# A change to a kernel

A Trainium2 kernel in raw Bass. Each change is traced through the code before it is run; then its result is given, and at the end why.

## The inputs

From the reference program:

~~~python
kernel_name = 'mk_xattn_seq_d1_seqx_r4_c247e5'
~~~

The reference program's inputs, by name, type and shape:

~~~text
x: float32 [64, 128, 512]
ctx_2048: float32 [64, 128, 512]
L0_xattn_ln1_w: float32 [512]
L0_xattn_ln1_b: float32 [512]
L0_xattn_ln2_w: float32 [512]
L0_xattn_ln2_b: float32 [512]
L0_xattn_maa_x: float32 [512]
L0_xattn_maa_w: float32 [512]
L0_xattn_maa_k: float32 [512]
L0_xattn_maa_v: float32 [512]
L0_xattn_maa_r: float32 [512]
L0_xattn_maa_g: float32 [512]
L0_xattn_maa_w1: float32 [512, 160]
L0_xattn_maa_w2: float32 [5, 32, 512]
L0_xattn_time_decay: float32 [512]
L0_xattn_decay_w1: float32 [512, 64]
L0_xattn_decay_w2: float32 [64, 512]
L0_xattn_faaaa: float32 [32, 16, 1]
L0_xattn_Wr: float32 [512, 512]
L0_xattn_Wk: float32 [512, 512]
L0_xattn_Wv: float32 [512, 512]
L0_xattn_Wg: float32 [512, 512]
L0_xattn_Wo: float32 [512, 512]
L0_xattn_gn_w: float32 [512]
L0_xattn_gn_b: float32 [512]
L0_xattn_fmaa_k: float32 [512]
L0_xattn_fmaa_r: float32 [512]
L0_xattn_fWk: float32 [512, 512]
L0_xattn_fWr: float32 [512, 512]
L0_xattn_fWv: float32 [512, 512]
~~~

## The kernel

This version passes the check below. Parts that the changes do not touch are left out, as marked.

~~~python
from contextlib import ExitStack
import concourse.bass as bass
from concourse import mybir
F32 = mybir.dt.float32
F32R = mybir.dt.float32r
ALU = mybir.AluOpType
ACT = mybir.ActivationFunctionType
P = 128
GB = 4
T = GB * P
CT = 4
C = CT * P
S = 16
HT = P // S
DM, DD = 32, 64
EPS = 1e-5
NF = 5
BANKS = 3
STEPS = CT * S
RING = 4
PRING = 3
LAG = 4
VECS = ["ln1_w", "ln1_b", "ln2_w", "ln2_b", "maa_x", "maa_w", "maa_k", "maa_v", "maa_r", "maa_g",
        "time_decay", "faaaa", "gn_w", "gn_b", "fmaa_k", "fmaa_r"]
MATS = ["Wr", "Wk", "Wv", "Wg", "Wo", "fWk", "fWr", "fWv"]
ORDER = [0, 2, 1, 4, 3]
ROUTE_T, ROUTE_V, PICK = 4 * 5 * DM, 2 * 3 * 64, 64
SELS = ["ident", "gather", "headsum", "center", "headmean"]
def beside_scan(c):
    if c + 1 < CT:
        return [f"proj2_{c + 1}", f"proj1_{c + 1}", None, f"proj3_{c + 1}"]
    return ["proj4_0", "proj4_1", None, "proj4_2"]
def after_quarter(c, quarter):
    return {0: [f"bonus_{c}"], 1: [f"center_{c - 1}"] if c else [],
            2: ([f"route_v{c + 1}_{h}" for h in range(2)] if c + 1 < CT else []) + ([f"var_{c - 1}"] if c else []),
            3: []}[quarter]
def general_uses():
    ours, ahead = [], []
    def now(*us):
        ours.extend(us)
    def nxt(*us):
        ours.extend(us)
        ahead.extend(us)
    for c in range(CT):
        for quarter, name in enumerate(beside_scan(c)):
            now(*([name] if name else []), *after_quarter(c, quarter))
    now("proj4_3", "center_3", "var_3")
    nxt("state", *[f"tr1_{c}" for c in range(CT)], "lora0", "lora1")
# ... lines 49 to 68 left out
    by_dve = ("bonus", "value", "proj4")
    return ours, ahead, {u: "dve" if u.startswith(by_dve) else "act" for u in ours}
def rwkv_kernel(nc, x, ctx_in, vecs, mats, maa_w1, maa_w2, decay_w1, decay_w2, sels, routes, out):
    NB = x.shape[0]
    NG = NB // GB
# ... lines 74 to 76 left out
    with ExitStack() as ctx:
        def sb(name, shape, dt=F32):
            return ctx.enter_context(nc.sbuf_tensor(name, shape, dt))
        def sem(name):
            return ctx.enter_context(nc.semaphore(name))
        vec = sb("vec", [P, len(VECS), CT])
        mat = {n: sb("m_" + n, [P, CT, C]) for n in MATS}
        w1 = sb("w1", [P, CT, NF * DM])
        w2 = sb("w2", [P, NF, C], F32R)
        dw1 = sb("dw1", [P, CT, DD])
        dw2 = sb("dw2", [P, C])
        sel = {n: sb("s_" + n, [P, P]) for n in SELS}
        spread = sb("spread", [P, 64, S], F32R)
        route_t = sb("route_t", [P, 4, 5 * DM], F32R)
        route_v = sb("route_v", [P, 2, 3 * 64], F32R)
        eps = sb("eps", [P, 1])
        spare = sb("spare", [P, 1])
        warm = sb("warm", [P, 1])
        x1 = sb("x1", [P, GB, C])
        st_cols = sb("st_cols", [P, CT, 2, GB])
        s0 = sb("s0", [P, GB, CT, S])
        stats = sb("stats", [P, 2, GB, 6])
        mv = sb("mv", [P, 2, GB, 2])
        lnv = sb("lnv", [P, 2, GB])
        rstd = sb("rstd", [P, 2, GB])
        xa = sb("xa", [P, CT, GB, P + 1])
        sx = sb("sx", [P, CT, T])
        buf = [sb(f"buf{i}", [P, CT, T]) for i in range(4)]
        xn = [buf[1], buf[0]]
        xxx = buf[1]
        mixed_in = [buf[0], buf[1], buf[2], buf[3], buf[0]]
        xk2, xr2 = buf[2], buf[3]
        bon = xa[:, :, :, :].rearrange("p c b l -> p (c b l)")[:, 0:T]
        rs = sb("rs", [P, T])
        th1 = rs
        dl = rs
        y_sb = sb("y_sb", [P, T])
        th0 = y_sb
        stage = [b[:, :, :].rearrange("p c t -> p (c t)") for b in buf[2:4]]
        w_sh = sb("w_sh", [P, CT, GB, P])
        x_in = w_sh[:, :, :, :].rearrange("p c b l -> p c (b l)")
        k_pad = sb("k_pad", [P, 2, GB, P + 1])
        v_pad = sb("v_pad", [P, 2, GB, P + 1])
        parts = sb("parts", [P, 2, T], F32R)
        routed = sb("routed", [P, 4, T], F32R)
        st_rows = v_pad[:, 0, :, 1:P + 1]
        r_sb = sb("r_sb", [P, CT, GB, P])
        kk = r_sb[:, :, :, :].rearrange("p c b l -> p c (b l)")
        yg = sb("yg", [P, CT, GB, P + 1])
        states = sb("states", [P, RING, GB, P])
        mixt = states[:, :, :, :].rearrange("p r b l -> p r (b l)")
# ... lines 128 to 132 left out
        bank = [ctx.enter_context(nc.psum_tensor(f"gen{i}", [P, T], F32)) for i in range(BANKS)]
        vb = [ctx.enter_context(nc.psum_tensor(f"vb{i}", [P, GB, P], F32)) for i in range(RING)]
        y_ps = ctx.enter_context(nc.psum_tensor("y_ps", [P, T], F32))
# ... lines 136 to 155 left out
        doubled = sem("doubled")
        part_high, part_low = sem("part_high"), sem("part_low")
        bcast, s0_put, kv, scanned, prodded, summed = (
            sem(n) for n in ("bcast", "s0_put", "kv", "scanned", "prodded", "summed"))
        bonus_in = sem("bonus_in")
        y_done = sem("y_done")
        squared = sem("squared")
        rooted = sem("rooted")
        z_done = sem("z_done")
        gate_done = sem("gate_done")
        wo_filled = sem("wo_filled")
# ... lines 167 to 173 left out
        def v_(name, c):
            return vec[:, VECS.index(name), c:c + 1]
        def at(g, count, n):
            return g * count + n
        def reuse(g, count, n, depth):
            return g * count + max(n + 1 - depth, 0)
        def wait_if(eng, s, value):
            if not (isinstance(value, int) and value <= 0):
                eng.wait_ge(s, value)
        def general_count(g, name, counted):
            ahead = [u for u in counted if u in ahead_names]
            if name in ahead_names:
                if isinstance(g, int) and g == 0:
                    return ahead.index(name) + 1
                g = g - 1
            return g * len(counted) + len(ahead) + counted.index(name) + 1
        def wait_filled(eng, g, name):
            eng.wait_ge(filled, general_count(g, name, names))
        def wait_drained(eng, g, name):
            eng.wait_ge(drained[who[name]], general_count(g, name, users[who[name]]))
        def mix_count(g, f, c):
            return at(g, NF * CT, ORDER.index(f) * CT + c + 1)
        def gbank(name):
            return bank[order[name] % BANKS]
        shifted_view = [xa[:, c, :, 0:P] for c in range(CT)]
        token_view = [xa[:, c, :, 1:P + 1] for c in range(CT)]
        shifted_view2 = [yg[:, c, :, 0:P] for c in range(CT)]
        token_view2 = [yg[:, c, :, 1:P + 1] for c in range(CT)]
        def b3(ap):
            return ap.rearrange("p (b l) -> p b l", b=GB)
        @block.sync
        def _(sp):
            def load_x(g, b):
                sp.dma_start(x_in[:, b, :], x[bass.ds(g * GB + b, 1)].rearrange("b l c -> (b l) c")).then_inc(
                    x_landed[b], 16)
            def load_state(g):
                for j in range(2):
                    sp.dma_start(st_rows[j * GB:(j + 1) * GB], ctx_in[bass.ds(g * GB, GB), j, :].rearrange(
                        "b (c n) -> b c n", c=CT)).then_inc(st_landed, 16)
            def load_s0(g):
                wait_if(sp, s0_put, at(g, STEPS, 0))
                for b in range(GB):
                    sp.dma_start(s0[:, b, :, :], ctx_in[bass.ds(g * GB + b, 1), 2:2 + S, :].rearrange(
                        "b (ct hp) (hl s t) -> (b hp hl s) ct t", ct=CT, hl=2, t=S)).then_inc(s0_landed, 16)
            def load_residual(g):
                wait_if(sp, stored, at(g, 16 * GB, 0))
                sp.dma_start(x1[:, :, :], x[bass.ds(g * GB, GB)].rearrange("b l c -> l b c")).then_inc(res_landed, 16)
            def store(g):
                for b in range(GB):
                    sp.wait_ge(gated, at(g, GB, b + 1))
                    sp.dma_start(out[bass.ds(g * GB + b, 1)].rearrange("b l c -> (b l) c"),
                                 x1[:, b, :]).then_inc(stored, 16)
# ... lines 226 to 228 left out
            load_state(0)
            sp.dma_start(sel["ident"][:, :], sels["ident"]).then_inc(ident_in, 16)
            sp.dma_start(vec[:, :, :], vecs).then_inc(vec_in, 16)
            sp.dma_start(stage[0], maa_w2[:, 0:4 * C]).then_inc(stage_in, 16)
            sp.dma_start(stage[1][:, 0:C], maa_w2[:, 4 * C:5 * C]).then_inc(stage_in, 16)
            sp.dma_start(stage[1][:, C:C + ROUTE_T + ROUTE_V + PICK], routes).then_inc(stage_in, 16)
            for i, group in enumerate([
                    [(w1[:, :, :], maa_w1), (dw1[:, :, :], decay_w1), (dw2[:, :], decay_w2)],
                    [(mat[n][:, :, :], mats[n]) for n in ("Wv", "Wk", "Wr")],
                    [(sel[n][:, :], sels[n]) for n in SELS[1:]],
                    [(mat[n][:, :, :], mats[n]) for n in ("Wg", "Wo", "fWk", "fWr", "fWv")]]):
                for dst, src in group:
# ... lines 241 to 244 left out
            def after(g, last):
                nxt = g if last else g + 1
                for b in range(GB):
                    sp.wait_ge(scanned, at(g, STEPS, (b + 1) * S))
                    if b == 2:
                        load_state(nxt)
                    load_x(nxt, b)
                if not last:
                    load_s0(g + 1)
                store(g)
                if not last:
                    load_residual(g + 1)
# ... lines 257 to 262 left out
        def _(pe):
            def claim(g, name):
                same = [u for u in names if order[u] % BANKS == order[name] % BANKS]
                same_ahead = [u for u in same if u in ahead_names]
                n = same.index(name)
                if name in ahead_names and isinstance(g, int) and g == 0:
                    n = same_ahead.index(name)
                    if n:
                        wait_drained(pe, 0, same_ahead[n - 1])
                    return
                it = g - 1 if name in ahead_names else g
                if n == 0 and isinstance(it, int) and it == 0:
                    wait_drained(pe, 0, same_ahead[-1])
                    return
                it = it if n else it - 1
                wait_drained(pe, it + 1 if same[n - 1] in ahead_names else it, same[n - 1])
            def product(g, name, pairs, rows=P, ready=None):
                claim(g, name)
                for k, (lhsT, rhs) in enumerate(pairs):
                    if ready:
                        ready(k)
                    ins = pe.matmul(gbank(name)[0:rows, :], lhsT, rhs, start=(k == 0), stop=(k == len(pairs) - 1))
                ins.then_inc(filled, 1)
            def turn(g, name, srcs):
                claim(g, name)
                for n, src in enumerate(srcs):
                    ins = pe.transpose(gbank(name)[:, n * P:(n + 1) * P], src, sel["ident"][:, :])
                ins.then_inc(filled, 1)
            def route_ranks(g, f):
                pe.wait_ge(part_low, at(g, 2 + CT, 1 if f < 4 else 2))
                product(g, f"route_t{f}", [(route_t[:, f % 4, 0:P], parts[:, 0, :]),
                                           (route_t[:, f % 4, DM:DM + P], parts[:, 1, :])])
            def route_half(g, c, h):
                pe.wait_ge(part_low, at(g, 2 + CT, 3 + c))
                product(g, f"route_v{c}_{h}", [(route_v[:, h, 64:64 + P], parts[:, 0, :]),
                                               (route_v[:, h, 0:P], parts[:, 1, :])])
            def mix(g, f, half):
                wait_drained(pe, g, f"route_t{f}")
                for c in (2 * half, 2 * half + 1):
                    if f != ORDER[0]:
                        pe.wait_ge(mix_drained, mix_count(g, ORDER[ORDER.index(f) - 1], c))
                    pe.matmul(vb[c][:, :, :], w2[:, f, c * P:(c + 1) * P], b3(routed[:, f % 4, :]), start=True,
                              stop=True).then_inc(mix_filled, 1)
            def mixed_ready(g, f, k):
                pe.wait_ge(mixed[k % 2], at(g, NF * CT // 2, ORDER.index(f) * CT // 2 + k // 2 + 1))
            def proj_operands(name):
                f, c = int(name[4]), int(name[6])
                m = mat[{1: "Wk", 2: "Wv", 3: "Wr", 4: "Wg"}[f]]
                return [(m[:, k, c * P:(c + 1) * P], mixed_in[f][:, k, :]) for k in range(CT)]
            def turn_state(g):
                pe.wait_ge(st_landed, at(g, 32, 32))
                turn(g, "state", [st_rows[:, c, :] for c in range(CT)])
            def front(g):
                pe.wait_ge(normed[0], at(g, GB, GB))
                for c in range(CT):
                    turn(g, f"tr1_{c}", [xn[0][:, b, c * P:(c + 1) * P] for b in range(GB)])
            def scan_bcast(g, m):
                c, j = m // S, m % S
                t = 4 * (j % 4) + j // 4
                if j == 0:
                    wait_drained(pe, g, f"route_v{c}_1")
                wait_if(pe, scanned, reuse(g, STEPS, m, RING))
                ins = pe.matmul(vb[m % RING][:, :, :],
                                spread[:, t % 8 * HT:(t % 8 + 1) * HT, :].rearrange("p h s -> p (h s)"),
                                b3(routed[:, 2 * (c % 2) + t // 8, :]), start=True, stop=True)
                ins.then_inc(bcast, 1)
            def scan_sum(g, m):
                c, i, q = m // S, m % S // 4, m % 4
                if m % S == 0:
                    wait_if(pe, y_done, at(g, CT, c))
                pe.wait_ge(prodded, at(g, STEPS, m + 1))
                pe.matmul(y_ps[32 * q:32 * q + 32, :], sel["gather"][:, 32 * i:32 * i + 32],
                          prods[:, m % PRING, :], start=(i == 0), stop=(i == 3)).then_inc(summed, 1)
            def center(g, c):
                pe.wait_ge(y_done, at(g, CT, c + 1))
                product(g, f"center_{c}", [(sel["center"][:, :], y_sb[:, :])])
            def variance(g, c):
                pe.wait_ge(squared, at(g, CT, c + 1))
                product(g, f"var_{c}", [(sel["headmean"][:, :], ysq)])
            def wo(g, b, k):
                wait_drained(pe, g, f"proj4_{k}")
                ins = pe.matmul(vb[b][:, :, :].rearrange("p b l -> p (b l)"), yg[:, k, b, 1:P + 1],
                                mat["Wo"][:, k, :], start=(k == 0), stop=(k == CT - 1))
                if k == CT - 1:
                    ins.then_inc(wo_filled, 1)
            def turn_second(g):
                for b in range(GB):
                    pe.wait_ge(normed[1], at(g, GB, b + 1))
                    for c in range(CT):
                        ins = pe.transpose(vb[c][:, b, :], xn[1][:, b, c * P:(c + 1) * P], sel["ident"][:, :])
                        if b == GB - 1:
                            ins.then_inc(turned2, 1)
            def key(g, c):
                product(g, f"key_{c}", [(mat["fWk"][:, k, c * P:(c + 1) * P], xk2[:, k, :]) for k in range(CT)],
                        ready=lambda k: pe.wait_ge(xk2_ready, at(g, CT, k + 1)) if c == 0 else None)
            def recept(g, b):
                if b == 0:
                    pe.wait_ge(xr2_ready, at(g, CT, CT))
                product(g, f"recept_{b}", [(xr2[:, k, b * P:(b + 1) * P], mat["fWr"][:, k, :]) for k in range(CT)])
            def value(g, b):
                if b == 0:
                    wait_drained(pe, g, "key_3")
                product(g, f"value_{b}", [(kk[:, k, b * P:(b + 1) * P], mat["fWv"][:, k, :]) for k in range(CT)])
            def decay(g, c):
                product(g, f"proj0_{c}", [(dw2[:, c * P:(c + 1) * P], dl[:, :])])
            def ahead(g, before=None):
                def prev(work, n):
                    if before is not None:
                        work(before, n)
                product(g, "lora0", [(w1[:, k, 0:P], xxx[:, k, :]) for k in range(CT)],
                        ready=lambda k: pe.wait_ge(mixed_x, at(g, CT, k + 1)))
                product(g, "lora1", [(w1[:, k, P:P + DM], xxx[:, k, :]) for k in range(CT)], DM)
                prev(key, 0)
                route_ranks(g, 0)
                prev(key, 1)
                route_ranks(g, 2)
                mix(g, 0, 0)
                prev(key, 2)
                mix(g, 0, 1)
                prev(key, 3)
                route_ranks(g, 1)
                prev(recept, 0)
                route_ranks(g, 3)
                mix(g, 2, 0)
                prev(value, 0)
                mix(g, 2, 1)
                product(g, "decay_in", [(dw1[:, k, :], mixed_in[0][:, k, :]) for k in range(CT)], DD,
                        ready=lambda k: mixed_ready(g, 0, k))
                prev(recept, 1)
                route_ranks(g, 4)
                mix(g, 1, 0)
                prev(value, 1)
                mix(g, 1, 1)
                if before is None:
                    pe.wait_ge(w_in[1], 16 * 3)
                product(g, "proj2_0", proj_operands("proj2_0"), ready=lambda k: mixed_ready(g, 2, k))
                prev(recept, 2)
                mix(g, 4, 0)
                prev(value, 2)
                mix(g, 4, 1)
                route_half(g, 0, 0)
                prev(recept, 3)
                route_half(g, 0, 1)
                wait_drained(pe, g, "decay_in")
                decay(g, 0)
                mix(g, 3, 0)
                prev(value, 3)
                decay(g, 1)
                mix(g, 3, 1)
                decay(g, 2)
                product(g, "proj1_0", proj_operands("proj1_0"), ready=lambda k: mixed_ready(g, 1, k))
                decay(g, 3)
                product(g, "proj3_0", proj_operands("proj3_0"), ready=lambda k: mixed_ready(g, 3, k))
            def group(g, first=False):
                if first:
                    pe.wait_ge(w_in[2], 16 * (len(SELS) - 1))
                    pe.wait_ge(w_in[3], 16 * 5)
                for m in range(STEPS + LAG):
# ... lines 421 to 424 left out
                    if name:
# ... lines 426 to 431 left out
                        if k == CT - 1:
                            ins.then_inc(filled, 1)
                    if m >= LAG:
                        scan_sum(g, m - LAG)
# ... lines 436 to 440 left out
                    if j == 7 and c >= 1:
                        center(g, c - 1)
                    if j == 11 and c + 1 < CT:
                        route_half(g, c + 1, 0)
                        route_half(g, c + 1, 1)
                    if j == 11 and c >= 1:
                        variance(g, c - 1)
                wo(g, 0, 0)
                wo(g, 0, 1)
                center(g, CT - 1)
                wo(g, 1, 0)
                wo(g, 1, 1)
# ... lines 453 to 475 left out
        def _(act):
            act.wait_ge(vec_in, 16)
            act.wait_ge(preset, 5)
            def take_ln(g, n):
                act.wait_ge(stat[n], at(g, 2 * GB, 2 * GB))
                act.activation(lnv[:, n, :], mv[:, n, :, 1], ACT.Ln, bias=eps[:, :]).then_inc(lnv_done[n], 1)
            def take_rstd(g, n):
                act.wait_ge(lnv_done[n], at(g, 1, 1))
                act.activation(rstd[:, n, :], lnv[:, n, :], ACT.Exp, scale=-0.5).then_inc(rstd_done[n], 1)
            def load_ln_table():
                act.activation(warm[:, :], eps[:, :], ACT.Ln)
            def move(g, name, dst, func=ACT.Copy, rows=P):
                wait_filled(act, g, name)
                src = gbank(name)[0:rows, :]
                act.activation(dst, b3(src) if len(dst.shape) == 3 else src, func).then_inc(drained["act"], 1)
            def take_state(g):
                wait_filled(act, g, "state")
                act.activation(st_cols[:, :, :, :].rearrange("p c j b -> p c (j b)"),
                               gbank("state")[:, :].rearrange("p (c n) -> p c n", c=CT)[:, :, 0:2 * GB],
                               ACT.Copy).then_inc(drained["act"], 1)
                wait_drained(act, g, "state")
                act.activation(xa[:, :, :, 0], st_cols[:, :, 1, :], ACT.Copy).then_inc(edge[0], 1)
            def first_norm(g):
                for c in range(CT):
                    wait_filled(act, g, f"tr1_{c}")
                    act.activation(token_view[c], b3(gbank(f"tr1_{c}")[:, :]), ACT.Identity, bias=v_("ln1_b", c),
                                   scale=v_("ln1_w", c)).then_inc(drained["act"], 1)
            def second_norm(g):
                for c in range(CT):
                    act.wait_ge(turned2, at(g, CT, c + 1))
                    act.activation(token_view2[c], vb[c][:, :, :], ACT.Identity, bias=v_("ln2_b", c),
                                   scale=v_("ln2_w", c)).then_inc(xc_done, 1)
            def take_v(g, c):
                if c >= 2:
                    wait_drained(act, g, f"bonus_{c - 2}")
                move(g, f"proj2_{c}", v_pad[:, c % 2, :, 1:P + 1])
                wait_drained(act, g, f"proj2_{c}")
                wait_filled(act, g, f"route_v{c - 1}_1" if c else "route_t4")
                act.activation(b3(parts[:, 0, :]), v_pad[:, c % 2, :, 0:P], ACT.Copy).then_inc(part_high, 1)
            def take_routed(g, c):
                for h in range(2):
                    move(g, f"route_v{c}_{h}", routed[:, 2 * (c % 2) + h, :])
            def silu(g, c):
                name = f"proj4_{c}"
                wait_filled(act, g, name)
                act.activation(gbank(name)[:, :], gbank(name)[:, :], ACT.Silu).then_inc(gate_done, 1)
            def center_square(g, c):
                name = f"center_{c}"
                wait_filled(act, g, name)
                act.activation(ysq, gbank(name)[:, :], ACT.Square).then_inc(squared, 1)
                act.activation(y_sb[:, :], gbank(name)[:, :], ACT.Copy).then_inc(drained["act"], 1)
            def take_ln_var(g, c):
                name = f"var_{c}"
                wait_filled(act, g, name)
                act.activation(gbank(name)[:, :], gbank(name)[:, :], ACT.Ln, bias=eps[:, :]).then_inc(rooted, 1)
            def inverse_root(g, c):
                name = f"var_{c}"
                act.wait_ge(rooted, at(g, CT, c + 1))
                act.activation(rs[:, :], gbank(name)[:, :], ACT.Exp, scale=-0.5).then_inc(drained["act"], 1)
            def key(g, c):
                name = f"key_{c}"
                wait_filled(act, g, name)
                act.activation(gbank(name)[:, :], gbank(name)[:, :], ACT.Relu).then_inc(relu_done, 1)
                act.wait_ge(relu_done, at(g, CT, c + 1))
                act.activation(kk[:, c, :], gbank(name)[:, :], ACT.Square).then_inc(drained["act"], 1)
            def recept(g, b):
                if b >= 2:
                    act.wait_ge(gated, at(g, GB, b - 1))
                move(g, f"recept_{b}", rr[:, b % 2], ACT.Sigmoid)
            def decay(g, c):
                name = f"proj0_{c}"
                wait_filled(act, g, name)
                act.activation(gbank(name)[:, :], gbank(name)[:, :], ACT.Exp,
                               bias=v_("time_decay", c)).then_inc(doubled, 1)
                act.wait_ge(doubled, at(g, CT, c + 1))
                act.activation(w_sh[:, c, :, 1:P], b3(gbank(name)[:, :])[:, :, 0:P - 1], ACT.Exp,
                               scale=-1.0).then_inc(drained["act"], 1)
            def ahead(g, before=None):
                def prev(work, n):
                    if before is not None:
                        work(before, n)
                move(g, "lora0", th0[:, :], ACT.Tanh)
                wait_drained(act, g, "lora0")
                act.activation(parts[:, 0, :], th0[:, :], ACT.Copy).then_inc(part_high, 1)
                move(g, "lora1", th1[0:DM, :], ACT.Tanh, DM)
                prev(key, 0)
                move(g, "route_t0", routed[:, 0, :])
                prev(key, 1)
                move(g, "route_t2", routed[:, 2, :])
                prev(key, 2)
                prev(key, 3)
                move(g, "route_t1", routed[:, 1, :])
                prev(recept, 0)
                move(g, "route_t3", routed[:, 3, :])
                wait_filled(act, g, "route_t3")
                act.activation(parts[0:DM, 0, :], th1[0:DM, :], ACT.Copy).then_inc(part_high, 1)
                act.wait_ge(part_low, at(g, 2 + CT, 2))
                move(g, "decay_in", dl[0:DD, :], ACT.Tanh, DD)
                prev(recept, 1)
                move(g, "route_t4", routed[:, 0, :])
                take_v(g, 0)
                prev(recept, 2)
                move(g, "route_v0_0", routed[:, 0, :])
                prev(recept, 3)
                move(g, "route_v0_1", routed[:, 1, :])
                decay(g, 0)
                decay(g, 1)
                decay(g, 2)
                if before is not None:
                    act.wait_ge(gated, at(before, GB, GB - 1))
                move(g, "proj1_0", k_pad[:, 0, :, 1:P + 1])
                decay(g, 3)
                move(g, "proj3_0", r_sb[:, 0, :, :])
            def group(g):
                act.wait_ge(s0_landed, at(g, 16 * GB, 16 * GB))
                for m in range(STEPS):
                    c, j = m // S, m % S
                    act.wait_ge(bcast, at(g, STEPS, m + 1))
                    act.activation(vb[m % RING][:, :, 0], s0[:, :, c, 4 * (j % 4) + j // 4],
                                   ACT.Copy).then_inc(s0_put, 1)
                    if j == 3 and c + 1 < CT:
                        take_v(g, c + 1)
                    if j == 3 and c == CT - 1:
                        silu(g, 0)
                    if j == 7 and c == CT - 1:
                        silu(g, 1)
                    if j == 8 and c >= 1:
                        center_square(g, c - 1)
                    if j == 11 and c + 1 < CT:
                        take_routed(g, c + 1)
                    if j == 7 and c + 1 < CT:
                        if c + 1 >= 2:
                            act.wait_ge(kv, at(g, STEPS, c * S))
                        move(g, f"proj1_{c + 1}", k_pad[:, (c + 1) % 2, :, 1:P + 1])
                    if j == 12 and c >= 1:
                        take_ln_var(g, c - 1)
                    if j == 14 and c >= 1:
                        inverse_root(g, c - 1)
                    if j == 15:
                        if c + 1 < CT:
                            move(g, f"proj3_{c + 1}", r_sb[:, c + 1, :, :])
                        else:
                            silu(g, 2)
                silu(g, 3)
                center_square(g, CT - 1)
                load_ln_table()
                take_ln_var(g, CT - 1)
                take_ln(g + 1, 0)
                inverse_root(g, CT - 1)
                take_rstd(g + 1, 0)
                load_ln_table()
                act.activation(yg[:, :, :, 0], st_cols[:, :, 0, :], ACT.Copy).then_inc(edge[1], 1)
                act.wait_ge(edge[1], at(g, 1, 1))
                take_state(g + 1)
                first_norm(g + 1)
                take_ln(g, 1)
                take_rstd(g, 1)
                second_norm(g)
                ahead(g + 1, g)
            take_ln(0, 0)
            take_rstd(0, 0)
            take_state(0)
            first_norm(0)
# ... lines 639 to 643 left out
        def _(dve):
            dve.memset(v_pad[:, :, :, :], 0.0).then_inc(preset, 1)
            dve.memset(eps[:, :], EPS).then_inc(preset, 1)
            dve.memset(k_pad[:, :, :, 0], 1.0).then_inc(preset, 1)
# ... lines 648 to 651 left out
            def convert():
# ... lines 653 to 663 left out
                for dst, src in w2_pieces:
                    dve.tensor_tensor(dst[64:P], src[64:P], dst[64:P].bitcast(F32), ALU.subtract).then_inc(converted, 1)
            def statistics(n, rows, b):
                dve.bn_stats(stats[:, n, b, :], rows[:, b, :]).then_inc(stat[n], 1)
            def aggregate(g, n):
                dve.wait_ge(stat[n], at(g, 2 * GB, GB))
                dve.memset(spare[:, :], 0.0)
                for b in range(GB):
                    dve.bn_aggr(mv[:, n, b, :], stats[:, n, b, :]).then_inc(stat[n], 1)
            def normalise(g, n, rows):
                dve.wait_ge(rstd_done[n], at(g, 1, 1))
                for b in range(GB):
                    dve.tensor_scalar(xn[n][:, b, :], rows[:, b, :], mv[:, n, b, 0:1], rstd[:, n, b:b + 1],
                                      ALU.subtract, ALU.mult).then_inc(normed[n], 1)
            def first_statistics(g, b):
                dve.wait_ge(x_landed[b], at(g, 16, 16))
                statistics(0, x_in, b)
            def first_normalise(g):
                normalise(g, 0, x_in)
                dve.wait_ge(normed[0], at(g, GB, GB))
                dve.memset(w_sh[:, :, :, 0], 0.0).then_inc(zeroed, 1)
            def mix_x(g, c):
                if c == 0:
                    wait_filled(dve, g, f"tr1_{CT - 1}")
                dve.wait_ge(shifted, at(g, CT, c + 1))
                dve.scalar_tensor_tensor(out=b3(xxx[:, c, :]), in0=b3(sx[:, c, :]), scalar=v_("maa_x", c),
                                         in1=token_view[c], op0=ALU.mult, op1=ALU.add).then_inc(mixed_x, 1)
            def mix(g, f, half):
                name = ("maa_w", "maa_k", "maa_v", "maa_r", "maa_g")[f]
                for c in (2 * half, 2 * half + 1):
                    dve.wait_ge(mix_filled, mix_count(g, f, c))
                    if f == ORDER[0] and c == 0:
                        wait_if(dve, xr2_ready, at(g, CT, 0))
                    wait_if(dve, mixed[c % 2], reuse(g, NF * 2, ORDER.index(f) * 2 + c // 2, 2))
                    dve.scalar_tensor_tensor(out=mixt[:, c, :], in0=vb[c][:, :, :].rearrange("p b l -> p (b l)"),
                                             scalar=v_(name, c), in1=sx[:, c, :], op0=ALU.add,
                                             op1=ALU.mult).then_inc(mix_drained, 1)
                c = 2 * half + 1
                dve.wait_ge(mix_drained, mix_count(g, f, c))
                dve.tensor_tensor(b3(mixed_in[f][:, c, :]), b3(mixt[:, c, :]), token_view[c],
                                  ALU.add).then_inc(mixed[1], 1)
            def rest(g, n, rows, whole):
                dve.wait_ge(part_high, at(g, 2 + CT, n + 1))
                dst, high = parts[0:rows, 1, :], parts[0:rows, 0, :].bitcast(F32)
                if len(whole.shape) == 3:
                    dst, high = b3(dst), b3(high)
                dve.tensor_tensor(dst, whole, high, ALU.subtract).then_inc(part_low, 1)
            def take_y(g, c):
                dve.wait_ge(summed, at(g, STEPS, (c + 1) * S))
                dve.tensor_tensor(y_sb[:, :], y_ps[:, :], bon, ALU.add).then_inc(y_done, 1)
            def scale_y(g, c):
                wait_drained(dve, g, f"var_{c}")
                wait_drained(dve, g, f"center_{c}")
                dve.scalar_tensor_tensor(out=token_view2[c], in0=b3(y_sb[:, :]), scalar=v_("gn_w", c),
                                         in1=b3(rs[:, :]), op0=ALU.mult, op1=ALU.mult).then_inc(z_done, 1)
            def gate_y(g, c):
                dve.wait_ge(z_done, at(g, CT, c + 1))
                dve.wait_ge(gate_done, at(g, CT, c + 1))
                dve.scalar_tensor_tensor(out=token_view2[c], in0=token_view2[c], scalar=v_("gn_b", c),
                                         in1=b3(gbank(f"proj4_{c}")[:, :]), op0=ALU.add,
                                         op1=ALU.mult).then_inc(drained["dve"], 1)
            def residual(g, b):
                dve.wait_ge(wo_filled, at(g, GB, b + 1))
                dve.tensor_tensor(x1[:, b, :], vb[b][:, :, :].rearrange("p b l -> p (b l)"), x1[:, b, :],
                                  ALU.add).then_inc(residual_done, 1)
                dve.wait_ge(residual_done, at(g, GB, b + 1))
            def mix_key(g, c):
                dve.wait_ge(xc_done, at(g, CT, c + 1))
                dve.tensor_tensor(b3(sx2[:, c, :]), shifted_view2[c], token_view2[c],
                                  ALU.subtract).then_inc(shifted2, 1)
                dve.wait_ge(shifted2, at(g, CT, c + 1))
                dve.scalar_tensor_tensor(out=b3(xk2[:, c, :]), in0=b3(sx2[:, c, :]), scalar=v_("fmaa_k", c),
                                         in1=token_view2[c], op0=ALU.mult, op1=ALU.add).then_inc(xk2_ready, 1)
            def mix_recept(c):
                dve.scalar_tensor_tensor(out=b3(xr2[:, c, :]), in0=b3(sx2[:, c, :]), scalar=v_("fmaa_r", c),
                                         in1=token_view2[c], op0=ALU.mult, op1=ALU.add).then_inc(xr2_ready, 1)
            def finish(g, b):
                wait_filled(dve, g, f"value_{b}")
                wait_drained(dve, g, f"recept_{b}")
                dve.tensor_tensor(rr[:, b % 2], b3(gbank(f"value_{b}")[:, :]), rr[:, b % 2],
                                  ALU.mult).then_inc(drained["dve"], 1)
                wait_drained(dve, g, f"value_{b}")
                dve.tensor_tensor(b3(x1[:, b, :]), rr[:, b % 2], b3(x1[:, b, :]), ALU.add).then_inc(gated, 1)
            def ahead(g, before=None):
                def prev(b):
                    if before is not None:
                        finish(before, b)
                rest(g, 0, P, th0[:, :])
                if before is not None:
                    for c in range(CT):
                        mix_recept(c)
                mix(g, 0, 0)
                mix(g, 0, 1)
                rest(g, 1, DM, th1[0:DM, :])
                mix(g, 2, 0)
                prev(0)
                mix(g, 2, 1)
                mix(g, 1, 0)
                prev(1)
                mix(g, 1, 1)
                mix(g, 4, 0)
                rest(g, 2, P, v_pad[:, 0, :, 0:P])
                prev(2)
                mix(g, 4, 1)
                mix(g, 3, 0)
                prev(3)
                mix(g, 3, 1)
            def group(g):
                for m in range(STEPS + 1):
                    c, j = m // S, m % S
                    if m < STEPS:
                        if j == 0:
                            wait_drained(dve, g, f"proj1_{c}")
                        dve.wait_ge(s0_put, at(g, STEPS, m + 1))
                        dve.tensor_tensor(vb[m % RING][:, :, :], vb[m % RING][:, :, :], k_pad[:, c % 2, :, 0:P],
                                          ALU.mult).then_inc(kv, 1)
                    if m >= 1:
                        n = m - 1
                        if n == 0:
                            dve.wait_ge(zeroed, at(g, 1, 1))
                            for done in mixed:
                                dve.wait_ge(done, at(g, NF * 2, NF * 2))
                        if n % S == 0:
                            wait_drained(dve, g, f"proj0_{n // S}")
                        dve.wait_ge(kv, at(g, STEPS, n + 1))
                        wait_if(dve, prodded, reuse(g, STEPS, n, RING))
                        dve.tensor_tensor_scan(states[:, n % RING, :, :].rearrange("p b l -> p (b l)"),
                                               w_sh[:, n // S, :, :].rearrange("p b l -> p (b l)"),
                                               vb[n % RING][:, :, :].rearrange("p b l -> p (b l)"),
                                               0.0, ALU.mult, ALU.add).then_inc(scanned, 1)
                    if m == STEPS:
                        continue
                    if j == 0:
                        wait_drained(dve, g, f"proj3_{c}")
                        dve.scalar_tensor_tensor(out=b3(rkf), in0=r_sb[:, c, :, :], scalar=v_("faaaa", c),
                                                 in1=k_pad[:, c % 2, :, 1:P + 1], op0=ALU.mult,
                                                 op1=ALU.mult).then_inc(bonus_in, 1)
                    if j == 3 and c >= 1:
                        take_y(g, c - 1)
                    if j == 6:
                        wait_filled(dve, g, f"bonus_{c}")
                        dve.tensor_tensor(b3(bon), b3(gbank(f"bonus_{c}")[:, :]), v_pad[:, c % 2, :, 1:P + 1],
                                          ALU.mult).then_inc(drained["dve"], 1)
                    if j == 7 and c + 1 < CT:
                        rest(g, c + 3, P, v_pad[:, (c + 1) % 2, :, 0:P])
                    if j == 15 and c >= 1:
                        scale_y(g, c - 1)
                    if j == 5 and c == CT - 1:
                        gate_y(g, 0)
                    if j == 9 and c == CT - 1:
                        gate_y(g, 1)
                for b in range(GB - 1):
                    first_statistics(g + 1, b)
                take_y(g, CT - 1)
                gate_y(g, 2)
                first_statistics(g + 1, GB - 1)
                aggregate(g + 1, 0)
                scale_y(g, CT - 1)
                gate_y(g, CT - 1)
                first_normalise(g + 1)
                dve.wait_ge(res_landed, at(g, 16, 16))
                for b in range(GB):
                    residual(g, b)
                    statistics(1, x1, b)
                aggregate(g, 1)
                mix_x(g + 1, 0)
                normalise(g, 1, x1)
                for c in range(1, CT):
                    mix_x(g + 1, c)
                dve.wait_ge(edge[1], at(g, 1, 1))
                for c in range(CT):
                    mix_key(g, c)
# ... lines 836 to 848 left out
        def _(pool):
            def shift(g):
                pool.wait_ge(edge[0], at(g, 1, 1))
                for c in range(CT):
                    wait_drained(pool, g, f"tr1_{c}")
                    pool.tensor_tensor(b3(sx[:, c, :]), shifted_view[c], token_view[c],
                                       ALU.subtract).then_inc(shifted, 1)
            def mix(g, f):
                for c in (0, 2):
                    pool.wait_ge(mix_drained, mix_count(g, f, c))
                    if c == 0 and f == 1:
                        wait_drained(pool, g, "lora1")
                    if c == 0 and f == 4:
                        wait_filled(pool, g, "decay_in")
                    pool.tensor_tensor(b3(mixed_in[f][:, c, :]), b3(mixt[:, c, :]), token_view[c],
                                       ALU.add).then_inc(mixed[0], 1)
            def ahead(g):
                shift(g)
                for f in ORDER:
                    mix(g, f)
            def group(g):
                for m in range(STEPS):
                    if m % S == 0:
                        wait_drained(pool, g, f"proj3_{m // S}")
                    pool.wait_ge(scanned, at(g, STEPS, m + 1))
                    wait_if(pool, summed, reuse(g, STEPS, m, PRING))
                    pool.tensor_tensor(b3(prods[:, m % PRING, :]), states[:, m % RING, :, :],
                                       r_sb[:, m // S, :, :], ALU.mult).then_inc(prodded, 1)
                ahead(g + 1)
            ahead(0)
            group(0)
            with pool.Fori(1, NG) as g:
                group(g)
def kernel(**inputs):
    import numpy as np
    import concourse.bacc as bacc
    from concourse.bass_utils import run_bass_kernel_spmd
    def arr(name):
        return np.asarray(inputs["L0_xattn_" + name])
    def perm(a, axis):
        a = np.moveaxis(a, axis, 0)
        a = a.reshape(CT, HT, S, *a.shape[1:]).swapaxes(1, 2).reshape(a.shape)
        return np.moveaxis(a, 0, axis)
    def tiles(a):
        return np.ascontiguousarray(a.reshape(CT, P, -1).transpose(1, 0, 2))
    arrays = {"x": np.ascontiguousarray(inputs["x"]), "ctx_in": np.ascontiguousarray(inputs["ctx_2048"])}
    cols = [perm(arr(n), 0) if n in ("gn_w", "gn_b") else arr(n).reshape(C) for n in VECS]
    arrays["vecs"] = np.ascontiguousarray(np.stack(cols).reshape(len(VECS), CT, P).transpose(2, 0, 1))
    for n in MATS:
        w = arr(n).T
# ... lines 899 to 904 left out
    arrays["maa_w2"] = np.tile(arr("maa_w2").transpose(1, 0, 2).reshape(DM, NF * C), (4, 1))
# ... lines 906 to 914 left out
    consts = {"ident": np.eye(P), "gather": gather.reshape(P, 128),
              "headsum": same_ny, "center": np.eye(P) - same_yy / S, "headmean": same_yy / S}
    p, n5, n3 = np.arange(P)[:, None, None], np.arange(5 * DM), np.arange(3 * 64)
    rt = (p == DM * np.arange(4)[:, None] + n5 % DM) & (n5 // DM % 2 == 0)
# ... lines 919 to 924 left out
    ap = {n: nc.dram_tensor("in_" + n, a.shape, F32, kind="ExternalInput").ap() for n, a in arrays.items()}
    shape = inputs["x"].shape
    out = nc.dram_tensor("out_y", shape, F32, kind="ExternalOutput").ap()
    rwkv_kernel(nc, ap["x"], ap["ctx_in"], ap["vecs"], {n: ap["m_" + n] for n in MATS}, ap["maa_w1"], ap["maa_w2"],
# ... lines 929 to 932 left out
~~~

## The check

Each version is built for the chip and then run in the instruction-level simulator with its race detector on. The run must end, and the outputs must be finite and agree with the reference within bounds. A version can fail by a data race, a semaphore race, a deadlock, NaN or inf, wrong values, a read of memory that it has not written, or a refusal by the build. The simulator fills memory that was never written with NaN and refuses most reads of bytes that still belong to an earlier tile.

## Change 1, to the kernel above

~~~diff
--- before.py
+++ after.py
@@ -106,7 +106,7 @@
         xxx = buf[1]
         mixed_in = [buf[0], buf[1], buf[2], buf[3], buf[0]]
         xk2, xr2 = buf[2], buf[3]
-        bon = xa[:, :, :, :].rearrange("p c b l -> p (c b l)")[:, 0:T]
+        bon = [xa[:, i, :, 0:P] for i in range(2)]
         rs = sb("rs", [P, T])
         th1 = rs
         dl = rs
@@ -281,7 +281,9 @@
                 for k, (lhsT, rhs) in enumerate(pairs):
                     if ready:
                         ready(k)
-                    ins = pe.matmul(gbank(name)[0:rows, :], lhsT, rhs, start=(k == 0), stop=(k == len(pairs) - 1))
+                    out_ps = gbank(name)[0:rows, :]
+                    ins = pe.matmul(b3(out_ps) if len(rhs.shape) == 3 else out_ps, lhsT, rhs, start=(k == 0),
+                                    stop=(k == len(pairs) - 1))
                 ins.then_inc(filled, 1)
             def turn(g, name, srcs):
                 claim(g, name)
@@ -334,8 +336,9 @@
                 pe.matmul(y_ps[32 * q:32 * q + 32, :], sel["gather"][:, 32 * i:32 * i + 32],
                           prods[:, m % PRING, :], start=(i == 0), stop=(i == 3)).then_inc(summed, 1)
             def center(g, c):
+                wait_drained(pe, g, f"bonus_{c}")
                 pe.wait_ge(y_done, at(g, CT, c + 1))
-                product(g, f"center_{c}", [(sel["center"][:, :], y_sb[:, :])])
+                product(g, f"center_{c}", [(sel["center"][:, :], b3(y_sb[:, :])), (sel["center"][:, :], bon[c % 2])])
             def variance(g, c):
                 pe.wait_ge(squared, at(g, CT, c + 1))
                 product(g, f"var_{c}", [(sel["headmean"][:, :], ysq)])
@@ -519,6 +522,11 @@
                 name = f"proj4_{c}"
                 wait_filled(act, g, name)
                 act.activation(gbank(name)[:, :], gbank(name)[:, :], ACT.Silu).then_inc(gate_done, 1)
+            def take_y(g, c):
+                if c:
+                    act.wait_ge(z_done, at(g, CT, c))
+                act.wait_ge(summed, at(g, STEPS, (c + 1) * S))
+                act.activation(y_sb[:, :], y_ps[:, :], ACT.Copy).then_inc(y_done, 1)
             def center_square(g, c):
                 name = f"center_{c}"
                 wait_filled(act, g, name)
@@ -593,6 +601,8 @@
                     act.wait_ge(bcast, at(g, STEPS, m + 1))
                     act.activation(vb[m % RING][:, :, 0], s0[:, :, c, 4 * (j % 4) + j // 4],
                                    ACT.Copy).then_inc(s0_put, 1)
+                    if j == 5 and c >= 1:
+                        take_y(g, c - 1)
                     if j == 3 and c + 1 < CT:
                         take_v(g, c + 1)
                     if j == 3 and c == CT - 1:
@@ -617,6 +627,7 @@
                         else:
                             silu(g, 2)
                 silu(g, 3)
+                take_y(g, CT - 1)
                 center_square(g, CT - 1)
                 load_ln_table()
                 take_ln_var(g, CT - 1)
@@ -708,9 +719,6 @@
                 if len(whole.shape) == 3:
                     dst, high = b3(dst), b3(high)
                 dve.tensor_tensor(dst, whole, high, ALU.subtract).then_inc(part_low, 1)
-            def take_y(g, c):
-                dve.wait_ge(summed, at(g, STEPS, (c + 1) * S))
-                dve.tensor_tensor(y_sb[:, :], y_ps[:, :], bon, ALU.add).then_inc(y_done, 1)
             def scale_y(g, c):
                 wait_drained(dve, g, f"var_{c}")
                 wait_drained(dve, g, f"center_{c}")
@@ -798,14 +806,12 @@
                         dve.scalar_tensor_tensor(out=b3(rkf), in0=r_sb[:, c, :, :], scalar=v_("faaaa", c),
                                                  in1=k_pad[:, c % 2, :, 1:P + 1], op0=ALU.mult,
                                                  op1=ALU.mult).then_inc(bonus_in, 1)
-                    if j == 3 and c >= 1:
-                        take_y(g, c - 1)
                     if j == 6:
                         wait_filled(dve, g, f"bonus_{c}")
-                        dve.tensor_tensor(b3(bon), b3(gbank(f"bonus_{c}")[:, :]), v_pad[:, c % 2, :, 1:P + 1],
+                        if c >= 2:
+                            wait_filled(dve, g, f"center_{c - 2}")
+                        dve.tensor_tensor(bon[c % 2], b3(gbank(f"bonus_{c}")[:, :]), v_pad[:, c % 2, :, 1:P + 1],
                                           ALU.mult).then_inc(drained["dve"], 1)
-                    if j == 7 and c + 1 < CT:
-                        rest(g, c + 3, P, v_pad[:, (c + 1) % 2, :, 0:P])
                     if j == 15 and c >= 1:
                         scale_y(g, c - 1)
                     if j == 5 and c == CT - 1:
@@ -814,7 +820,6 @@
                         gate_y(g, 1)
                 for b in range(GB - 1):
                     first_statistics(g + 1, b)
-                take_y(g, CT - 1)
                 gate_y(g, 2)
                 first_statistics(g + 1, GB - 1)
                 aggregate(g + 1, 0)
@@ -872,6 +877,11 @@
                         wait_drained(pool, g, f"proj3_{m // S}")
                     pool.wait_ge(scanned, at(g, STEPS, m + 1))
                     wait_if(pool, summed, reuse(g, STEPS, m, PRING))
+                    if m % S == 6 and m // S + 1 < CT:
+                        c = m // S + 1
+                        pool.wait_ge(part_high, at(g, 2 + CT, c + 3))
+                        pool.tensor_tensor(b3(parts[:, 1, :]), v_pad[:, c % 2, :, 0:P],
+                                           b3(parts[:, 0, :].bitcast(F32)), ALU.subtract).then_inc(part_low, 1)
                     pool.tensor_tensor(b3(prods[:, m % PRING, :]), states[:, m % RING, :, :],
                                        r_sb[:, m // S, :, :], ALU.mult).then_inc(prodded, 1)
                 ahead(g + 1)
~~~

### Trace

Step 1. The diff, hunk by hunk.
- `bon` becomes two [P, GB, P] views, `xa[:, i, :, 0:P]`, in place of one flat view.
- `product` gives `matmul` a three-dimensional output when `rhs` is three-dimensional.
- PE `center` waits on `bonus_{c}` and adds a second matmul reading `bon[c % 2]`.
- ACT gains `take_y`: waits on `z_done` and `summed`, reads `y_ps`, writes `y_sb`, increments `y_done`.
- The ACT loop calls it at `j == 5 and c >= 1`; a last call follows `silu(g, 3)`.
- DVE loses `take_y` (at `j == 3` and after the loop) and the `rest` at `j == 7`. Its `bonus` gains a wait on `center_{c - 2}`.
- Pool gains the `rest` subtraction at `m % S == 6`, before the product, with `part_high` and `part_low`.

Step 2. The two `bon` views. Row stride is 129 and each row takes columns 0 to 127, so view 0 lies in `xa[:, 0]` and view 1 in `xa[:, 1]`. They do not overlap. Does a write hit x tokens still being read? The first write is at DVE m = 6. At n = 0 DVE has waited `for done in mixed: dve.wait_ge(done, at(g, NF * 2, NF * 2))`, and the mixes are the last token readers. At the other end, `take_state(g + 1)` writes `xa[:, :, :, 0]` on ACT after `center_square(g, CT - 1)`, whose `wait_filled` on center_3 covers the PE read of view 1. The center_2 read came earlier on PE, where the Trainium skill (TensorE page) has matmuls complete in program order. Closed.

Step 3. Reuse inside a group. bonus_2 overwrites view 0, read by center_0; `wait_filled(dve, g, f"center_{c - 2}")` orders it. center_0 is issued at PE m = 23 and bonus_2 is at DVE m = 38, so the wait points backwards. Writer before reader: `wait_drained(pe, g, f"bonus_{c}")`. Closed.

Step 4. The matmul pair. Both stationary and moving operands are F32 in SBUF, and the output is 512 fp32, one bank. `start` is on k = 0 only, so the second matmul adds. The result is center·(y + bonus), as before, and `center_square` then puts the centred value into `y_sb`. `rhs` is three-dimensional only in `center`, as other printed calls use flat operands. Values hold.

Step 5. `y_sb` hazards. take_y(c) overwrites what scale_y(c-1) reads; `act.wait_ge(z_done, at(g, CT, c))` needs c increments, and scale_y(c-1) gives the c-th. PE's read by center_{c-1} finished before `center_square(c-1)`, earlier on ACT. For c = 0 the reader on another engine is `rest(g, 0, ...)` of th0 on DVE; ACT has since passed `act.wait_ge(part_low, at(g, 2 + CT, 2))`. ACT may read PSUM and write SBUF. No race here.

Step 6. Can `y_done` be reached in time? Its first waiter is in `scan_sum`: `if m % S == 0: wait_if(pe, y_done, at(g, CT, c))`. PE calls it as `if m >= LAG: scan_sum(g, m - LAG)` with LAG = 4. Run g = 0:
- PE iteration m = 19 runs scan_sum(15), so `summed` can reach 16.
- PE iteration m = 20 runs scan_sum(16): c = 1, waiting for `y_done` >= 1.
- ACT gives that from take_y(0), at c = 1, j = 5, which is m = 21.
- Before it, in that same iteration, stands `act.wait_ge(bcast, at(g, STEPS, m + 1))`, that is `bcast` >= 22.

`bcast` is incremented once per `scan_bcast`. The 22nd is scan_bcast(21).

Step 7. Where is scan_bcast(21) on PE's queue? The call is in left-out text of the PE `group` loop. The printed loop is `for m in range(STEPS + LAG)`, with sums trailing by LAG. That shape says the broadcast of iteration m is issued in iteration m, with four extra trips for the sums. On that reading 21 broadcasts (0 to 20) stand at or before PE iteration 20, and scan_bcast(21) comes after the blocked wait. A broadcast pushed one step ahead would escape this, but nothing printed shows one.

Step 8. Does anything else free the cycle? `y_done` is now incremented only by ACT's `take_y`, since the DVE one is deleted. The final ACT call is after all 64 trips. PE is one in-order stream for waits, and the reordering the Trainium skill describes for TensorE only pulls weight loads ahead of matmuls; it does not carry scan_bcast(21) past a semaphore wait. ACT is strict FIFO. So PE waits for ACT's take_y(0), ACT waits for PE's broadcast 21.

Step 9. How did the old order avoid this? DVE ran take_y at j = 3, m = 19, after `s0_put` >= 20, hence 20 broadcasts, which PE has issued by its iteration 19. It then waited `summed` >= 16, from the same PE iteration. The margin was j = 3 against LAG = 4. Moving to j = 5 crosses it, and the cycle does not depend on timing.

Step 10. Pool's new subtraction. At m = 6 it waits `part_high` >= 4, given by take_v(1) on ACT m = 3; no cycle there. SBUF only, so legal for GpSimd. Is `v_pad[:, (c+1) % 2]` overwritten too early? take_v(c+3) waits on bonus_{c+1} drained, which lies behind broadcasts of block c+1, which need `route_half`, which waits on this `part_low`. The old readers of `parts[:, 1, :]` are covered by ACT's `wait_filled` on the previous route before `part_high`. `part_low` increments 1 to 3 come from DVE, and route_v0 on PE needs count 3 before the scan starts, so the order of the two incrementers is fixed. Closed.

Step 11. The tail. take_y(3) needs `z_done` 3 from scale_y(2) at DVE m = 63, and `summed` 64 from PE's last trips. Neither depends on take_y(3); proj4_3's exact place is left out. It is not reached if step 8 holds.

Step 12. Weighing. Buffers, values and the moved subtraction hold on the printed lines. The fault met first is the wait cycle at PE m = 20 against ACT m = 21 in the very first group, on every schedule, given broadcasts issued at their own iteration. The residual doubt is only the left-out call site of `scan_bcast`. The forecast is a deadlock.

Verdict before the run: it deadlocks (chance of passing: 6 in 100).

### Result

The version deadlocked.

~~~text
DeadlockException: Deadlock detected!
simulate(): machine quiescent with 11 timeline(s) still parked — deadlock:
  Core 0: PE waits for ACT, ACT waits for PE.
  The program has branches, so an instruction said to be still to come may never run.
  Core 0: PE is stuck at I-518 (EventSemaphore, just before kernel.py:336): y_done (Sem147) is 0 and must be >= 1. ACT I-2274 (Activation, kernel.py:529) would add 1, but comes 1 instruction after I-2272, where ACT is stuck; 7 more instructions would add to it.
  Core 0: ACT is stuck at I-2272 (Activation, kernel.py:602): bcast (Sem140) is 21 and must be >= 22. PE I-521 (Matmult, kernel.py:327) would add 1, but comes 2 instructions after I-518, where PE is stuck; 106 more instructions would add to it.
  Core 0: DVE is stuck at I-3422 (TensorTensor, kernel.py:786): s0_put (Sem141) is 21 and must be >= 22. ACT I-2272 (Activation, kernel.py:602) would add 1, but ACT is stuck at it; 106 more instructions would add to it.
  Core 0: SP is stuck at I-87 (DMACopy, kernel.py:207): scanned 
~~~

## Trying a fix

Step 6 found this fault. `y_done` 0 of 1 is PE's wait before scan_sum(16); `bcast` 21 of 22 is ACT's wait at m = 21, before take_y(0). The 21 confirms that broadcast 20 precedes that sum. A repair needs take_y by ACT's j = 4. DVE's `s0_put` follows; SP's line is cut.

~~~diff
--- before.py
+++ after.py
@@ -602,5 +602,5 @@
                     act.activation(vb[m % RING][:, :, 0], s0[:, :, c, 4 * (j % 4) + j // 4],
                                    ACT.Copy).then_inc(s0_put, 1)
-                    if j == 5 and c >= 1:
+                    if j == 4 and c >= 1:
                         take_y(g, c - 1)
                     if j == 3 and c + 1 < CT:
~~~

At m = 20 ACT needs `bcast` 21, which the message shows already given, and `summed` 16 from PE iteration 19. Thus `y_done` no longer needs a later broadcast, and blocks 2 and 3 repeat the distance. For take_y(c), scale_y(c - 1) lies before the next block on DVE. The last take_y follows silu(3); proj4_3 likely precedes center_3 on PE, as in the list of names. Left-out aliases and that tail are the remaining risks; the buffers otherwise stay ordered. Chance of passing: 85 in 100.

The patched version passed the check.

The run confirms that ACT's `j == 4` is early enough in every block and that the tail ends; the patched version was not run on a chip. It cures the cycle, keeps the whole move to ACT and Pool, and gives up one trip of distance for `take_y`. "A repair needs take_y by ACT's j = 4" is too strict: with `LAG = 5` broadcast 21 would also precede scan_sum(16), untested. The place of proj4_3 was a guess at left-out lines.

## Why change 1 failed

Two in-order streams must not each stand at a wait that only an instruction behind the other's wait can meet, and the same holds for a longer ring of streams; the rule follows from the code. Before the change `take_y` on DVE, at `j == 3`, stayed inside PE's `LAG = 4`. A chip would hang too (not run). The Trainium skill's page on debugging hangs lists unsatisfiable semaphore waits, and its TensorE page allows only weight loads to be pulled ahead, with ACT strict FIFO.

The trace in hindsight. The forecast was right. Steps 6 to 8 decided it and hold. Step 7 rested on the left-out call of `scan_bcast` and inferred its place from the loop's shape; the first message settled that doubt. Step 9 placed the margin at `j == 3` against `LAG = 4`; the patched version shows that `j == 4` still lies within it. The second matmul in `center`, the two `bon` views and Pool's subtraction, closed in steps 2 to 5 and 10, also stand in the patched version, which passed the check. Step 11's tail, with proj4_3's place left out, passed there as well.

To carry over. When the producer of a semaphore moves to another engine or a later loop trip, write down for each trip what that engine must already have waited for, and compare it with what the consumer has issued when it blocks, its lag included.
